# A change to a kernel

A Trainium2 kernel in Tile. Each change is traced through the code before it is run; then its result is given, and at the end why.

## The inputs

From the reference program:

~~~python
kernel_name = 'mk_decoder_postln_d1_seqx_r8_1e11f3'
~~~

The reference program's inputs, by name, type and shape:

~~~text
x: float32 [32, 64, 256]
ctx_512: float32 [32, 64, 64]
L0_attn_memory: float32 [256, 128]
L0_attn_Wq: float32 [1024, 256]
L0_attn_Wk: float32 [1024, 128]
L0_attn_Wv: float32 [1024, 128]
L0_attn_Wo: float32 [256, 1024]
L0_attn_log_beta: float32 [8]
L0_attn_g_state: float32 [256]
L0_attn_b_state: float32 [256]
L0_attn_g_mem: float32 [128]
L0_attn_b_mem: float32 [128]
L0_xattn_Wq: float32 [2048, 256]
L0_xattn_w_kc_q: float32 [16, 128, 192]
L0_xattn_w_kc_kv: float32 [16, 128, 64]
L0_xattn_W_qr: float32 [16, 192, 64]
L0_xattn_W_kr: float32 [16, 64, 64]
L0_xattn_Wo: float32 [256, 2048]
L0_ffn_weight: float32 [256, 256]
L0_ffn_scale_weight: float32 [256]
L0_ffn_bias: float32 [256]
~~~

## The kernel

This version passes the check below.

~~~python
from contextlib import ExitStack
import numpy as np
import concourse.bass as bass
import concourse.tile as tile
from concourse import mybir
from concourse.masks import make_identity
from concourse._compat import with_exitstack
F32 = mybir.dt.float32
AF = mybir.ActivationFunctionType
ALU = mybir.AluOpType
AX = mybir.AxisListType
PSUM = bass.MemoryType.PSUM
P = 128
NT = 2048
D = 256
NPAIR = NT // (2 * P)
H = 8
N = 256
MD = 128
STEPS = 3
NEWTON = 7
XG = 8
DC = 64
EPS = 1e-5
TOP = 8
NS = D + H
SLACK = 1e-3
STREAMS = 3
GUESS = (-0.472, 2.806)
@with_exitstack
def decoder_kernel(ctx: ExitStack, tc: tile.TileContext, t: dict, out: bass.AP):
    nc = tc.nc
    const = ctx.enter_context(tc.tile_pool(name="const", bufs=1))
    ps_s = ctx.enter_context(tc.tile_pool(name="ps_s", bufs=3, space=PSUM))
    ps_t = ctx.enter_context(tc.tile_pool(name="ps_t", bufs=2, space=PSUM))
    ps_m = ctx.enter_context(tc.tile_pool(name="ps_m", bufs=2, space=PSUM))
    ps_o = ctx.enter_context(tc.tile_pool(name="ps_o", bufs=1, space=PSUM))
    nc.scalar.add_instruction(
        mybir.InstLoadActFuncSet(
            name=nc.get_next_instruction_name(), engine=mybir.EngineType.Activation, ins=[], outs=[], act_func_set_id=6
        )
    )
    ident = const.tile([P, P], F32, name="ident")
    make_identity(nc, ident)
    eps = const.tile([P, 1], F32, name="eps")
    nc.gpsimd.memset(eps, EPS)
    one = const.tile([P, 1], F32, name="one")
    nc.gpsimd.memset(one, 1.0)
    first = const.tile([P, 2 * H, TOP], F32, name="first")
    nc.gpsimd.memset(first, 1.0)
    nc.gpsimd.memset(first[:, :, 0:1], 0.0)
    inv_k = const.tile([P, 1, TOP], F32, name="inv_k")
    rsq_k = const.tile([P, 1, TOP], F32, name="rsq_k")
    for k in range(TOP):
        nc.gpsimd.memset(inv_k[:, :, k : k + 1], 1.0 / (k + 1))
        nc.gpsimd.memset(rsq_k[:, :, k : k + 1], float(1.0 / np.sqrt(k + 1)))
    WK = const.tile([P, 2, H, N], F32, name="WK")
    VK = const.tile([P, 2, H, N], F32, name="VK")
    VO = const.tile([P, 2, H, NS], F32, name="VO")
    B = const.tile([P, 2, XG * P], F32, name="B")
    C = const.tile([P, XG, D], F32, name="C")
    fw = const.tile([P, 2, D], F32, name="fw")
    fb = const.tile([P, D], F32, name="fb")
    gb = const.tile([P, 2, 2], F32, name="gb")
    kvr = const.tile([P, NT // P, DC], F32, name="kvr")
    sums = const.tile([P, NPAIR, STEPS, 2, H], F32, name="sums")
    small = ctx.enter_context(tc.tile_pool(name="small", bufs=4))
    def ln_apply(dst, x2, n):
        st = small.tile([P, 2, 6], F32, tag="ln_st", name="ln_st")
        mv = small.tile([P, 2, 2], F32, tag="ln_mv", name="ln_mv")
        rs = small.tile([P, 2], F32, tag="ln_rs", name="ln_rs")
        tt = small.tile([P, 2], F32, tag="ln_tt", name="ln_tt")
        for j in range(n):
            nc.vector.bn_stats(st[:, j, :], x2[:, j, :])
            nc.vector.bn_aggr(mv[:, j, :], st[:, j, :])
        var = mv[:, 0:n, 1]
        rs, tt = rs[:, 0:n], tt[:, 0:n]
        nc.scalar.activation(rs, var, AF.Ln, bias=eps)
        nc.scalar.activation(rs, rs, AF.Exp, scale=-0.5)
        nc.vector.scalar_tensor_tensor(tt, var, EPS, rs, ALU.add, ALU.mult)
        nc.vector.scalar_tensor_tensor(tt, tt, -0.5, rs, ALU.mult, ALU.mult)
        nc.vector.scalar_tensor_tensor(rs, tt, 1.5, rs, ALU.add, ALU.mult)
        for j in range(n):
            nc.vector.tensor_scalar(
                dst[:, j, :], x2[:, j, :], mv[:, j, 0:1], rs[:, j : j + 1], ALU.subtract, ALU.mult
            )
    with tc.tile_pool(name="aprep", bufs=1) as ap1, tc.tile_pool(name="aload", bufs=3) as ap3:
        mem = ap1.tile([P, 2, MD], F32, name="mem")
        nc.sync.dma_start(mem, t["memory"].rearrange("(c p) d -> p c d", p=P))
        gbm = ap1.tile([P, 2], F32, name="gbm")
        nc.sync.dma_start(gbm[:, 0:1], t["g_mem"].rearrange("(p o) -> p o", o=1))
        nc.sync.dma_start(gbm[:, 1:2], t["b_mem"].rearrange("(p o) -> p o", o=1))
        hb = ap1.tile([P, H], F32, name="hb")
        nc.sync.dma_start(hb, t["log_beta"].partition_broadcast(P))
        for c in range(2):
            nc.scalar.dma_start(gb[:, c, 0:1], t["g_state"][c * P : (c + 1) * P].rearrange("(p o) -> p o", o=1))
            nc.scalar.dma_start(gb[:, c, 1:2], t["b_state"][c * P : (c + 1) * P].rearrange("(p o) -> p o", o=1))
        nc.scalar.activation(hb, hb, AF.Exp)
        nc.vector.tensor_scalar_mul(hb, hb, 0.5)
        mz = ap1.tile([P, 2, MD], F32, name="mz")
        ln_apply(mz, mem, 2)
        mnT = ap1.tile([P, N], F32, name="mnT")
        pt = ps_t.tile([P, 4, P], F32, tag="pt", name="pt_mem")
        for c in range(2):
            nc.tensor.transpose(pt[:, c, :], mz[:, c, :], ident)
        nc.vector.tensor_scalar(
            mnT, pt[:, 0:2, :].rearrange("p c n -> p (c n)"), gbm[:, 0:1], gbm[:, 1:2], ALU.mult, ALU.add
        )
        nc.gpsimd.memset(VO[:, :, :, D:NS], 0.0)
        for h in range(H):
            nc.gpsimd.memset(VO[:, :, h, D + h : D + h + 1], 1.0)
            wqv = ap3.tile([P, D + MD], F32, tag="wqv", name=f"wqv{h}")
            wk = ap3.tile([P, MD], F32, tag="wk", name=f"wk{h}")
            wo = ap3.tile([P, D], F32, tag="wo", name=f"wo{h}")
            rows = slice(h * P, (h + 1) * P)
            nc.sync.dma_start(wqv[:, 0:D], t["Wq"][rows, :])
            nc.sync.dma_start(wk, t["Wk"][rows, :])
            nc.sync.dma_start(wqv[:, D : D + MD], t["Wv"][rows, :])
            nc.sync.dma_start(wo, t["WoT"][rows, :])
            pg = ps_s.tile([P, 512], F32, tag="ps", name=f"pg{h}")
            nc.tensor.matmul(pg[:, 0 : D + MD], wk, wqv, start=True, stop=True)
            gp = ap3.tile([P, D + MD], F32, tag="gp", name=f"gp{h}")
            nc.scalar.copy(gp, pg[:, 0 : D + MD])
            pr = ps_m.tile([P, 512], F32, tag="pm", name=f"pr{h}")
            nc.tensor.matmul(pr[:, 0:N], gp[:, D : D + MD], mnT, start=True, stop=True)
            nc.tensor.matmul(pr[:, N : N + D], wqv[:, D : D + MD], wo, start=True, stop=True)
            ru = ap3.tile([P, N + D], F32, tag="ru", name=f"ru{h}")
            nc.scalar.activation(ru[:, 0:N], pr[:, 0:N], AF.Copy, scale=hb[:, h : h + 1])
            nc.scalar.copy(ru[:, N : N + D], pr[:, N : N + D])
            pk = ps_s.tile([P, 2, N], F32, tag="ps", name=f"pk{h}")
            for c in range(2):
                nc.tensor.matmul(pk[:, c, :], gp[:, c * P : (c + 1) * P], mnT, start=True, stop=True)
            nc.vector.tensor_scalar_mul(WK[:, :, h, :], pk, hb[:, h : h + 1])
            for c in range(2):
                last = small.tile([P, 1], F32, tag="last", name="last")
                pv = ps_m.tile([P, 512], F32, tag="pm", name=f"pv{h}_{c}")
                nc.tensor.matmul(pv, mnT[:, c * P : (c + 1) * P], ru, start=True, stop=True)
                nc.scalar.activation(last, pv[:, N - 1 : N], AF.Identity, scale=-1.0, bias=one)
                nc.vector.tensor_scalar(VK[:, c, h, :], pv[:, 0:N], last, None, ALU.add)
                nc.scalar.copy(VO[:, c, h, 0:D], pv[:, N : N + D])
        cs = ap1.tile([P, 2, DC], F32, tag="cs", name="cs")
        kv = ap1.tile([P, NT // P, DC], F32, tag="kv", name="kv")
        nc.gpsimd.dma_start(cs, t["rope"])
        nc.gpsimd.dma_start(kv, t["kv"].rearrange("(i p) d -> p i d", p=P))
        nc.gpsimd.dma_start(fw, t["fwT"].rearrange("(c p) o -> p c o", p=P))
        fs = ap1.tile([P, D], F32, name="fs")
        nc.gpsimd.dma_start(fs, t["fscale"].partition_broadcast(P))
        nc.gpsimd.dma_start(fb, t["fbias"].partition_broadcast(P))
        for c in range(2):
            nc.gpsimd.tensor_mul(fw[:, c, :], fw[:, c, :], fs)
        half = DC // 2
        wide = [P, NT // P, half]
        rot = ap1.tile([P, NT // P, DC], F32, tag="rot", name="rot")
        for a, b in ((0, half), (half, 0)):
            nc.gpsimd.tensor_mul(
                rot[:, :, a : a + half],
                kv[:, :, b : b + half],
                cs[:, 1:2, a : a + half].to_broadcast(wide),
            )
        nc.gpsimd.tensor_mul(kvr, kv, cs[:, 0:1, :].to_broadcast([P, NT // P, DC]))
        nc.gpsimd.tensor_add(kvr, kvr, rot)
    xload = ctx.enter_context(tc.tile_pool(name="xload", bufs=1))
    xp = ctx.enter_context(tc.tile_pool(name="xp", bufs=STREAMS + 1))
    wk2 = ctx.enter_context(tc.tile_pool(name="wk2", bufs=2))
    c4 = ctx.enter_context(tc.tile_pool(name="c4", bufs=4))
    sp = ctx.enter_context(tc.tile_pool(name="sp", bufs=STREAMS * H + 3))
    wp = ctx.enter_context(tc.tile_pool(name="wp", bufs=4))
    rp = ctx.enter_context(tc.tile_pool(name="rp", bufs=4))
    tp = ctx.enter_context(tc.tile_pool(name="tp", bufs=STREAMS))
    def prepare():
        for g in range(XG):
            wq = xload.tile([P, 2, D], F32, tag="xwq", name=f"xwq{g}")
            wc = xload.tile([96, 2, 2, P], F32, tag="xwc", name=f"xwc{g}")
            wr = xload.tile([64, 2, 192], F32, tag="xwr", name=f"xwr{g}")
            wkr = xload.tile([64, 2, DC], F32, tag="xwkr", name=f"xwkr{g}")
            wkv = xload.tile([P, 2, DC], F32, tag="xwkv", name=f"xwkv{g}")
            wo = xload.tile([P, 2, D], F32, tag="xwo", name=f"xwo{g}")
            rows = slice(g * 2 * P, (g + 1) * 2 * P)
            nc.sync.dma_start(wr, t["W_qrT"][g])
            nc.sync.dma_start(wkr, t["W_krT"][g])
            nc.sync.dma_start(wc, t["w_kc_qT"][g])
            nc.sync.dma_start(wq, t["xWq"][rows, :].rearrange("(h k) i -> k h i", k=P))
            nc.sync.dma_start(wkv, t["w_kc_kv"][2 * g : 2 * g + 2].rearrange("h k d -> k h d"))
            nc.sync.dma_start(wo, t["xWoT"][rows, :].rearrange("(h k) o -> k h o", k=P))
            pe = ps_m.tile([P, 512], F32, tag="pm", name=f"pe{g}")
            for h in range(2):
                for c in range(2):
                    at = (2 * h + c) * DC
                    nc.tensor.matmul(
                        pe[0:96, at : at + DC], wr[:, h, c * 96 : (c + 1) * 96], wkr[:, h, :], start=True, stop=True
                    )
            e_sb = xload.tile([96, 4, DC], F32, tag="xe", name=f"xe{g}")
            nc.scalar.copy(e_sb, pe[0:96, 0 : 4 * DC].rearrange("p (a d) -> p a d", d=DC))
            pf = ps_m.tile([P, 512], F32, tag="pm", name=f"pf{g}")
            for h in range(2):
                for c in range(2):
                    nc.tensor.matmul(
                        pf[:, h * DC : (h + 1) * DC], wc[:, h, c, :], e_sb[:, 2 * h + c, :], start=(c == 0), stop=(c == 1)
                    )
            f_sb = xload.tile([P, 2, DC], F32, tag="xf", name=f"xf{g}")
            nc.scalar.copy(f_sb, pf[:, 0 : 2 * DC].rearrange("p (a d) -> p a d", d=DC))
            pb = ps_m.tile([P, 512], F32, tag="pm", name=f"pb{g}")
            for c in range(2):
                for h in range(2):
                    at = (2 * c + h) * DC
                    nc.tensor.matmul(
                        pb[:, at : at + DC], wq[:, h, c * P : (c + 1) * P], f_sb[:, h, :], start=True, stop=True
                    )
            nc.vector.tensor_copy(
                B[:, :, g * P : (g + 1) * P], pb[:, 0 : 2 * P].rearrange("p (c d) -> p c d", d=P)
            )
            pc = ps_m.tile([P, 512], F32, tag="pm", name=f"pc{g}")
            for h in range(2):
                nc.tensor.matmul(pc[h * DC : (h + 1) * DC, 0:D], wkv[:, h, :], wo[:, h, :], start=True, stop=True)
            nc.scalar.copy(C[:, g, :], pc[:, 0:D])
            yield 8
    ROWS = 2 * H
    def row(name):
        return small.tile([P, ROWS], F32, tag=name, name=name)
    def scores(top, at, operands):
        ps = ps_s.tile([P, 2, N], F32, tag="ps", name="ps")
        for k in range(2):
            left, right = operands(k)
            for c in range(2):
                nc.tensor.matmul(ps[:, k, :], left[:, c, :], right[:, c, :], start=(c == 0), stop=(c == 1))
        s = sp.tile([P, 2, N], F32, tag="s", name="s")
        nc.scalar.copy(s, ps)
        for k in range(2):
            nc.vector.max(top[:, at + k, :], s[:, k, :])
        return s
    def guess(top):
        x1 = top[:, :, 0:1]
        y = tp.tile([P, ROWS, TOP], F32, tag="t_y", name="t_y")
        nc.vector.tensor_tensor(y, top, x1.to_broadcast([P, ROWS, TOP]), ALU.subtract)
        y2 = tp.tile([P, ROWS, TOP], F32, tag="t_y2", name="t_y2")
        nc.vector.tensor_mul(y2, y, y)
        m = tp.tile([P, ROWS, TOP], F32, tag="t_m", name="t_m")
        flat = lambda a: a.rearrange("p r k -> p (r k)")
        nc.vector.tensor_tensor_scan(flat(m), flat(first), flat(y), 0.0, ALU.mult, ALU.add)
        q = tp.tile([P, ROWS, TOP], F32, tag="t_q", name="t_q")
        nc.vector.tensor_tensor_scan(flat(q), flat(first), flat(y2), 0.0, ALU.mult, ALU.add)
        yield 0.8
        c1 = y2
        nc.vector.tensor_tensor(c1, m, inv_k.to_broadcast([P, ROWS, TOP]), ALU.mult)
        nc.vector.tensor_mul(m, m, c1)
        nc.vector.tensor_sub(m, m, q)
        nc.vector.tensor_scalar(m, m, 1.0, 1e-12, ALU.add, ALU.max)
        nc.scalar.activation(m, m, AF.Ln)
        nc.scalar.activation(m, m, AF.Exp, scale=0.5)
        yield 1.6
        nc.vector.tensor_tensor(m, m, rsq_k.to_broadcast([P, ROWS, TOP]), ALU.mult)
        nc.vector.tensor_sub(m, c1, m)
        nc.vector.tensor_tensor(m, m, y, ALU.min)
        tau = small.tile([P, ROWS, 1], F32, tag="tau8", name="tau8")
        nc.vector.tensor_reduce(tau, m, AX.X, ALU.max)
        d = row("d8")
        nc.vector.tensor_sub(d, y[:, :, TOP - 1], tau[:, :, 0])
        e = row("e8")
        nc.vector.tensor_scalar(e, d, GUESS[1], GUESS[0], ALU.mult, ALU.add)
        nc.vector.scalar_tensor_tensor(e, e, 0.0, d, ALU.max, ALU.mult)
        a = row("a0")
        nc.vector.scalar_tensor_tensor(a, tau[:, :, 0], -1.0, e, ALU.mult, ALU.subtract)
        yield 1.6
        return a
    def evaluate(s, bias, st):
        for j in range(2):
            for hp in range(H // 2):
                r = rp.tile([P, N, 2], F32, tag="r", name="r")
                for k in range(2):
                    at = j * H + 2 * hp + k
                    nc.scalar.activation(r[:, :, k], s[j][hp][:, k, :], AF.Relu, bias=bias[:, at : at + 1])
                nc.vector.bn_stats(st[:, j * (H // 2) + hp, :], r.rearrange("p n k -> p (n k)"))
                yield 0.8
    def norm(st):
        mean, m2 = st[:, :, 1:5:3], st[:, :, 2:6:3]
        f = small.tile([P, ROWS // 2, 2], F32, tag="f", name="f")
        nc.vector.scalar_tensor_tensor(f, mean, float(N), mean, ALU.mult, ALU.mult)
        nc.vector.tensor_add(f, f, m2)
        return mean, f
    def pairs(a):
        return a.rearrange("p (a k) -> p a k", k=2)
    def slope(mean, f, a):
        g = row("g")
        nc.vector.tensor_mul(pairs(g), mean, pairs(a))
        nc.vector.reciprocal(g, g)
        nc.vector.tensor_mul(pairs(g), f, pairs(g))
        lf = row("lf")
        nc.scalar.activation(pairs(lf), f, AF.Ln)
        e = row("e")
        nc.vector.scalar_tensor_tensor(e, lf, -1.0 / (2 * N), g, ALU.mult, ALU.mult)
        return g, e
    def threshold(s, top):
        x1 = top[:, :, 0]
        a = yield from guess(top)
        b = row("b")
        nc.vector.tensor_sub(b, a, x1)
        st = small.tile([P, ROWS // 2, 6], F32, tag="st", name="st")
        yield from evaluate(s, b, st)
        mean, f = norm(st)
        g0, e0 = slope(mean, f, a)
        yield 0.7
        ex = row("ex")
        nc.scalar.activation(ex, e0, AF.Exp)
        a1 = row("a1")
        nc.vector.tensor_mul(a1, a, ex)
        b = row("b")
        nc.vector.tensor_sub(b, a1, x1)
        w = row("w")
        nc.vector.scalar_tensor_tensor(w, e0, 1e-20, g0, ALU.add, ALU.mult)
        nc.vector.reciprocal(w, w)
        yield 0.7
        st = small.tile([P, ROWS // 2, 6], F32, tag="st", name="st")
        yield from evaluate(s, b, st)
        mean, f = norm(st)
        g1, e1 = slope(mean, f, a1)
        yield 0.7
        c = row("c")
        nc.vector.tensor_sub(c, g0, g1)
        nc.vector.tensor_mul(c, c, w)
        nc.vector.scalar_tensor_tensor(c, c, 0.5, e1, ALU.mult, ALU.mult)
        nc.vector.tensor_scalar(c, c, 0.5, -0.5, ALU.min, ALU.max)
        nc.vector.scalar_tensor_tensor(c, c, 1.0, e1, ALU.subtract, ALU.mult)
        h = row("h")
        nc.vector.scalar_tensor_tensor(h, c, 0.5, c, ALU.mult, ALU.mult)
        nc.vector.tensor_sub(h, h, c)
        nc.vector.scalar_tensor_tensor(h, h, 1.0, a1, ALU.add, ALU.mult)
        b = row("b")
        nc.vector.tensor_sub(b, h, x1)
        yield 1.4
        return b
    def threshold_long(s, top):
        x1 = top[:, :, 0]
        b = row("b")
        nc.vector.tensor_scalar(b, x1, -1.0, 1.0, ALU.mult, ALU.add)
        for it in range(NEWTON):
            st = small.tile([P, ROWS // 2, 6], F32, tag="st", name="st")
            yield from evaluate(s, b, st)
            mean, f = norm(st)
            d = row("d")
            rm = row("rm")
            nc.vector.reciprocal(pairs(rm), mean)
            if it == NEWTON - 1:
                nc.vector.tensor_scalar(pairs(d), f, 1.0, 0.5, ALU.subtract, ALU.mult)
            else:
                nc.scalar.activation(pairs(d), f, AF.Ln)
                nc.scalar.activation(d, d, AF.Exp, scale=0.5)
                nc.vector.tensor_sub(pairs(d), f, pairs(d))
            nc.vector.scalar_tensor_tensor(d, d, -1.0 / N, rm, ALU.mult, ALU.mult)
            new = row("b")
            nc.vector.tensor_add(new, b, d)
            b = new
            yield 1.0
        return b
    def weights(s, b, at):
        wT = wp.tile([P, 2, 2, P], F32, tag="wT", name="wT")
        for k in range(2):
            nc.vector.tensor_scalar(s[:, k, :], s[:, k, :], b[:, at + k : at + k + 1], 0.0, ALU.add, ALU.max)
        pt = ps_t.tile([P, 4, P], F32, tag="pt", name="pt_w")
        for k in range(2):
            for c in range(2):
                nc.tensor.transpose(pt[:, 2 * k + c, :], s[:, k, c * P : (c + 1) * P], ident)
        nc.scalar.activation(wT.rearrange("p h c n -> p (h c) n"), pt, AF.Square)
        return wT
    def transpose_pair(x2, name):
        pt = ps_t.tile([P, 4, P], F32, tag="pt", name=name)
        for c in range(2):
            for j in range(2):
                nc.tensor.transpose(pt[:, 2 * c + j, :], x2[:, j, c * P : (c + 1) * P], ident)
        return pt.rearrange("p (c j) n -> p c (j n)", c=2)
    def cross_tile(i, j, xT, y):
        kvd = wk2.tile([P, 2, DC], F32, tag="kvd", name="kvd")
        nc.gpsimd.tensor_copy(kvd, kvr[:, i : i + 1, :].to_broadcast([P, 2, DC]))
        bd = wk2.tile([P, 2, P], F32, tag="bd", name="bd")
        nc.gpsimd.memset(bd, 0.0)
        pt = ps_t.tile([P, 4, P], F32, tag="pt", name="pt_kv")
        nc.tensor.transpose(pt[:, 0, :], kvd.rearrange("p a d -> p (a d)"), ident)
        for a in range(2):
            rows = slice(a * DC, (a + 1) * DC)
            nc.vector.tensor_copy(bd[rows, :, rows], pt[rows, 0, :].rearrange("p (b l) -> p b l", b=2))
        pt = ps_t.tile([P, 4, P], F32, tag="pt", name="pt_bd")
        for b in range(2):
            nc.tensor.transpose(pt[:, b, :], bd[:, b, :], ident)
        kvbd = wk2.tile([P, 2, P], F32, tag="kvbd", name="kvbd")
        nc.scalar.copy(kvbd, pt[:, 0:2, :])
        yT = c4.tile([P, XG, P], F32, tag="c4", name="yT")
        for g in range(2):
            ps = ps_m.tile([P, 4, P], F32, tag="pm", name="py")
            for k in range(4):
                at = (4 * g + k) * P
                for c in range(2):
                    nc.tensor.matmul(
                        ps[:, k, :], B[:, c, at : at + P], xT[:, c, j * P : (j + 1) * P], start=(c == 0), stop=(c == 1)
                    )
            nc.scalar.copy(yT[:, 4 * g : 4 * g + 4, :], ps)
        e = c4.tile([P, 2 * XG, DC], F32, tag="c4", name="e")
        for g in range(2):
            ps = ps_m.tile([P, 4, P], F32, tag="pm", name="px")
            for k in range(4):
                for b in range(2):
                    rows = slice(b * DC, (b + 1) * DC)
                    nc.tensor.matmul(
                        ps[rows, k, :],
                        yT[:, 4 * g + k, rows],
                        bd[:, b, :],
                        start=True,
                        stop=True,
                    )
            psv = ps.rearrange("p k (h l) -> p (k h) l", h=2)
            mx = small.tile([P, 8, 1], F32, tag="xmx", name="xmx")
            nc.vector.tensor_reduce(mx, psv, AX.X, ALU.max)
            nc.vector.tensor_tensor(e[:, 8 * g : 8 * g + 8, :], psv, mx.to_broadcast([P, 8, DC]), ALU.subtract)
        nc.scalar.activation(e, e, AF.Exp)
        sm = small.tile([P, 2 * XG, 1], F32, tag="xsm", name="xsm")
        nc.vector.tensor_reduce(sm, e, AX.X, ALU.add)
        nc.vector.reciprocal(sm, sm)
        nc.gpsimd.tensor_mul(e, e, sm.to_broadcast([P, 2 * XG, DC]))
        yield 6
        ef = e.rearrange("p h l -> p (h l)")
        eT = c4.tile([P, XG, P], F32, tag="c4", name="eT")
        for g in range(2):
            pt = ps_t.tile([P, 4, P], F32, tag="pt", name="pt_e")
            for k in range(4):
                at = (4 * g + k) * P
                nc.tensor.transpose(pt[:, k, :], ef[:, at : at + P], ident)
            nc.scalar.copy(eT[:, 4 * g : 4 * g + 4, :], pt)
        cT = c4.tile([P, XG, P], F32, tag="c4", name="cT")
        for b in range(2):
            cols = slice(b * DC, (b + 1) * DC)
            pc = ps_m.tile([P, XG, DC], F32, tag="pm", name="pctx")
            nc.tensor.matmul(pc, kvbd[:, b, :], eT[:, :, cols], start=True, stop=True)
            nc.vector.tensor_copy(cT[:, :, cols], pc)
        po = ps_m.tile([P, D], F32, tag="pm", name="po_x")
        for g in range(XG):
            nc.tensor.matmul(po, cT[:, g, :], C[:, g, :], start=(g == 0), stop=(g == XG - 1))
        nc.vector.tensor_add(y[:, j, :], po, y[:, j, :])
        yield 6
    xv = t["x"].rearrange("(q j p) d -> q p j d", j=2, p=P)
    ov = out.rearrange("(q j p) d -> q p j d", j=2, p=P)
    HP = H // 2
    ITEMS = [(j, hp) for j in range(2) for hp in range(HP)]
    def pair(q, find):
        y = xp.tile([P, 2, D], F32, tag="x", name=f"x{q}")
        nc.sync.dma_start(y, xv[q])
        z = wk2.tile([P, 2, D], F32, tag="z", name=f"z{q}")
        ln_apply(z, y, 2)
        pt = transpose_pair(z, f"pt_z{q}")
        zT = wk2.tile([P, 2, 2 * P], F32, tag="xT", name=f"zT{q}")
        for c in range(2):
            nc.vector.tensor_scalar(zT[:, c, :], pt[:, c, :], gb[:, c, 0:1], gb[:, c, 1:2], ALU.mult, ALU.add)
        yield 4
        s = [[None] * HP, [None] * HP]
        top = tp.tile([P, ROWS, TOP], F32, tag="top", name="top")
        for j, hp in ITEMS:
            s[j][hp] = scores(
                top, j * H + 2 * hp, lambda k: (zT[:, :, j * P : (j + 1) * P], WK[:, :, 2 * hp + k, :])
            )
            yield 1.8
        for step in range(STEPS):
            b = yield from find(s, top)
            top = tp.tile([P, ROWS, TOP], F32, tag="top", name="top")
            ready = []
            po = None
            for n in range(len(ITEMS) + 1):
                if n < len(ITEMS):
                    j, hp = ITEMS[n]
                    ready.append(weights(s[j][hp], b, j * H + 2 * hp))
                if n == 0:
                    continue
                j, hp = ITEMS[n - 1]
                wT = ready.pop(0)
                if step < STEPS - 1:
                    s[j][hp] = scores(top, j * H + 2 * hp, lambda k: (wT[:, k], VK[:, :, 2 * hp + k, :]))
                    nc.gpsimd.tensor_copy(sums[:, q, step, j, 2 * hp : 2 * hp + 2], s[j][hp][:, :, N - 1])
                else:
                    if hp == 0:
                        po = ps_o.tile([P, NS], F32, tag="po", name="po_a")
                    for k in range(2):
                        for c in range(2):
                            nc.tensor.matmul(
                                po,
                                wT[:, k, c, :],
                                VO[:, c, 2 * hp + k, :],
                                start=(hp == 0 and k == 0 and c == 0),
                                stop=(hp == HP - 1 and k == 1 and c == 1),
                            )
                    if hp == HP - 1:
                        nc.vector.tensor_add(y[:, j, :], po[:, 0:D], y[:, j, :])
                        nc.vector.tensor_copy(sums[:, q, step, j, :], po[:, D:NS])
                yield 2.2
        ln_apply(y, y, 2)
        yield 2
        pt = transpose_pair(y, f"pt_x1{q}")
        xT = wk2.tile([P, 2, 2 * P], F32, tag="xT", name=f"x1T{q}")
        nc.scalar.copy(xT, pt)
        yield 2
        for j in range(2):
            yield from cross_tile(2 * q + j, j, xT, y)
        ln_apply(y, y, 2)
        yield 2
        pt = transpose_pair(y, f"pt_x2{q}")
        xT = wk2.tile([P, 2, 2 * P], F32, tag="xT", name=f"x2T{q}")
        nc.scalar.copy(xT, pt)
        for j in range(2):
            nc.gpsimd.tensor_add(y[:, j, :], y[:, j, :], fb)
            po = ps_m.tile([P, D], F32, tag="pm", name="po_f")
            for c in range(2):
                nc.tensor.matmul(po, xT[:, c, j * P : (j + 1) * P], fw[:, c, :], start=(c == 0), stop=(c == 1))
            nc.vector.tensor_add(y[:, j, :], po, y[:, j, :])
        o = wk2.tile([P, 2, D], F32, tag="z", name=f"o{q}")
        ln_apply(o, y, 2)
        nc.sync.dma_start(ov[q], o)
        yield 4
    def run(find, others):
        queue = list(range(NPAIR))
        running = [[18.0 * i, i, pair(queue.pop(0), find)] for i in range(STREAMS)]
        running += [[0.0, STREAMS + i, g] for i, g in enumerate(others)]
        while running:
            turn = min(running)
            try:
                turn[0] += next(turn[2])
            except StopIteration:
                if queue and turn[1] < STREAMS:
                    turn[2] = pair(queue.pop(0), find)
                else:
                    running.remove(turn)
    run(threshold, [prepare()])
    flat = sums.rearrange("p q s j h -> p (q s j h)")
    far = tp.tile([P, NPAIR * STEPS * ROWS], F32, tag="far", name="far", bufs=1)
    good = small.tile([P, 1], F32, tag="good", name="good")
    nc.vector.tensor_scalar(far, flat, 1.0 - SLACK, None, ALU.is_ge)
    nc.vector.scalar_tensor_tensor(far, flat, 1.0 + SLACK, far, ALU.is_le, ALU.mult)
    nc.vector.tensor_reduce(good, far, AX.X, ALU.add)
    pn = ps_m.tile([1, 1], F32, tag="pm", name="pn")
    nc.tensor.matmul(pn, good, one, start=True, stop=True)
    off = small.tile([1, 1], mybir.dt.int32, tag="off", name="off")
    nc.vector.tensor_scalar(off, pn, P * NPAIR * STEPS * ROWS - 0.5, None, ALU.is_le)
    again = nc.values_load(off[0:1, 0:1], min_val=0, max_val=1, skip_runtime_bounds_check_because="a comparison's result")
    with tc.If(again > 0):
        run(threshold_long, [])
def _arrays(a):
    f = np.ascontiguousarray
    xg = XG
    inv = (1.0 / np.float32(10000.0) ** (np.arange(0, DC, 2, dtype=np.float32) / np.float32(DC))).astype(np.float32)
    ang = np.arange(64, dtype=np.float32)[:, None] * inv[None, :]
    cos = np.repeat(np.cos(ang), 2, axis=-1)
    sin = np.repeat(np.sin(ang), 2, axis=-1)
    sin = np.concatenate([-sin[:, : DC // 2], sin[:, DC // 2 :]], axis=-1)
    rope = np.tile(np.stack([cos, sin], axis=1), (2, 1, 1)).astype(np.float32)
    return {
        "x": f(a["x"]).reshape(NT, D),
        "kv": f(a["ctx_512"]).reshape(NT, DC),
        "memory": f(a["L0_attn_memory"]),
        "Wq": f(a["L0_attn_Wq"]),
        "Wk": f(a["L0_attn_Wk"]),
        "Wv": f(a["L0_attn_Wv"]),
        "WoT": f(a["L0_attn_Wo"].T),
        "log_beta": f(a["L0_attn_log_beta"]),
        "g_state": f(a["L0_attn_g_state"]),
        "b_state": f(a["L0_attn_b_state"]),
        "g_mem": f(a["L0_attn_g_mem"]),
        "b_mem": f(a["L0_attn_b_mem"]),
        "xWq": f(a["L0_xattn_Wq"]),
        "w_kc_qT": f(a["L0_xattn_w_kc_q"].reshape(xg, 2, P, 2, 96).transpose(0, 4, 1, 3, 2)),
        "w_kc_kv": f(a["L0_xattn_w_kc_kv"]),
        "W_qrT": f(a["L0_xattn_W_qr"].reshape(xg, 2, 192, DC).transpose(0, 3, 1, 2)),
        "W_krT": f(a["L0_xattn_W_kr"].reshape(xg, 2, DC, DC).transpose(0, 3, 1, 2)),
        "xWoT": f(a["L0_xattn_Wo"].T),
        "fwT": f(a["L0_ffn_weight"].T),
        "fscale": f(a["L0_ffn_scale_weight"]),
        "fbias": f(a["L0_ffn_bias"]),
        "rope": f(rope),
    }
def kernel(**inputs):
    import concourse.bacc as _bacc
    from concourse.bass_utils import run_bass_kernel_spmd as _run
    nc = _bacc.Bacc("TRN2", target_bir_lowering=False, num_devices=1)
    arrays, args = {}, {}
    for name, a in _arrays({k: np.asarray(v) for k, v in inputs.items()}).items():
        arrays[f"in_{name}_dram"] = a
        args[name] = nc.dram_tensor(f"in_{name}_dram", a.shape, mybir.dt.from_np(a.dtype), kind="ExternalInput").ap()
    out = nc.dram_tensor("out_0_dram", (NT, D), F32, kind="ExternalOutput").ap()
    with tile.TileContext(nc) as tc:
        decoder_kernel(tc, args, out)
    r = _run(nc, [arrays], core_ids=[0])
    return np.asarray(r.results[0]["out_0_dram"]).reshape(32, 64, D)
~~~

## The check

Each version is built for the chip and then run in the instruction-level simulator with its race detector on. The run must end, and the outputs must be finite and agree with the reference within bounds. A version can fail by a data race, a semaphore race, a deadlock, NaN or inf, wrong values, a read of memory that it has not written, or a refusal by the build. The simulator fills memory that was never written with NaN and refuses most reads of bytes that still belong to an earlier tile. Tile gives a tile its slot at its first write; tiles of one tag take their slots in the order in which the code first writes them, while other ready work may be reordered; a deadlock over slots is found when the kernel is built. The race detector takes semaphore waits and drains, with what follows from them, as order. Queue order serves between TensorE's matmuls and transposes, except in the row-tile case below; on another engine it does not order a compute instruction's write after an earlier compute instruction's read, whatever the distance. It also counts as data races, when nothing orders them, two engines on one PSUM bank and 32-partition quadrant, reads included; two matmuls from different row tiles of one tiling mode into one bank and quadrant; and two Pool instructions in which different Q7 cores both read or both write the same 16 partitions, the cores being counted from each operand's start partition. A wait on an engine's compute instruction covers its earlier compute instructions. Most reads of SBUF or PSUM bytes last written under another tensor's name are refused, padding included.

## Change 1, to the kernel above

~~~diff
--- before.py
+++ after.py
@@ -18,7 +18,7 @@
 N = 256
 MD = 128
 STEPS = 3
-NEWTON = 7
+NEWTON = 10
 XG = 8
 DC = 64
 EPS = 1e-5
@@ -26,6 +26,8 @@
 NS = D + H
 SLACK = 1e-3
 STREAMS = 3
+OFFSET = 18.0
+SPREAD = 1.0
 GUESS = (-0.472, 2.806)
 @with_exitstack
 def decoder_kernel(ctx: ExitStack, tc: tile.TileContext, t: dict, out: bass.AP):
@@ -160,9 +162,9 @@
         nc.gpsimd.tensor_mul(kvr, kv, cs[:, 0:1, :].to_broadcast([P, NT // P, DC]))
         nc.gpsimd.tensor_add(kvr, kvr, rot)
     xload = ctx.enter_context(tc.tile_pool(name="xload", bufs=1))
-    xp = ctx.enter_context(tc.tile_pool(name="xp", bufs=STREAMS + 1))
+    xp = ctx.enter_context(tc.tile_pool(name="xp", bufs=STREAMS + 3))
     wk2 = ctx.enter_context(tc.tile_pool(name="wk2", bufs=2))
-    c4 = ctx.enter_context(tc.tile_pool(name="c4", bufs=4))
+    c4 = ctx.enter_context(tc.tile_pool(name="c4", bufs=3))
     sp = ctx.enter_context(tc.tile_pool(name="sp", bufs=STREAMS * H + 3))
     wp = ctx.enter_context(tc.tile_pool(name="wp", bufs=4))
     rp = ctx.enter_context(tc.tile_pool(name="rp", bufs=4))
@@ -438,7 +440,7 @@
     ov = out.rearrange("(q j p) d -> q p j d", j=2, p=P)
     HP = H // 2
     ITEMS = [(j, hp) for j in range(2) for hp in range(HP)]
-    def pair(q, find):
+    def pair(q, find, after):
         y = xp.tile([P, 2, D], F32, tag="x", name=f"x{q}")
         nc.sync.dma_start(y, xv[q])
         z = wk2.tile([P, 2, D], F32, tag="z", name=f"z{q}")
@@ -487,6 +489,8 @@
                         nc.vector.tensor_add(y[:, j, :], po[:, 0:D], y[:, j, :])
                         nc.vector.tensor_copy(sums[:, q, step, j, :], po[:, D:NS])
                 yield 2.2
+        after.append(rest(q, y))
+    def rest(q, y):
         ln_apply(y, y, 2)
         yield 2
         pt = transpose_pair(y, f"pt_x1{q}")
@@ -510,20 +514,28 @@
         ln_apply(o, y, 2)
         nc.sync.dma_start(ov[q], o)
         yield 4
-    def run(find, others):
+    def run(find, other):
         queue = list(range(NPAIR))
-        running = [[18.0 * i, i, pair(queue.pop(0), find)] for i in range(STREAMS)]
-        running += [[0.0, STREAMS + i, g] for i, g in enumerate(others)]
-        while running:
-            turn = min(running)
+        done = []
+        now = [OFFSET * i for i in range(STREAMS)] + [0.0]
+        work = [pair(queue.pop(0), find, done) for i in range(STREAMS)] + [other]
+        while True:
+            i = min((t, i) for i, t in enumerate(now) if work[i])[1] if any(work) else None
+            if i is None:
+                break
             try:
-                turn[0] += next(turn[2])
+                took = next(work[i])
+                if i == STREAMS and not (other and work[i] is other):
+                    took *= SPREAD / (1 + len(done)) if any(work[:STREAMS]) else 1.0
+                now[i] += took
             except StopIteration:
-                if queue and turn[1] < STREAMS:
-                    turn[2] = pair(queue.pop(0), find)
-                else:
-                    running.remove(turn)
-    run(threshold, [prepare()])
+                work[i] = None
+                if i < STREAMS and queue:
+                    work[i] = pair(queue.pop(0), find, done)
+            if work[STREAMS] is None and done:
+                work[STREAMS] = done.pop(0)
+                now[STREAMS] = max(now[STREAMS], now[i])
+    run(threshold, prepare())
     flat = sums.rearrange("p q s j h -> p (q s j h)")
     far = tp.tile([P, NPAIR * STEPS * ROWS], F32, tag="far", name="far", bufs=1)
     good = small.tile([P, 1], F32, tag="good", name="good")
@@ -536,7 +548,7 @@
     nc.vector.tensor_scalar(off, pn, P * NPAIR * STEPS * ROWS - 0.5, None, ALU.is_le)
     again = nc.values_load(off[0:1, 0:1], min_val=0, max_val=1, skip_runtime_bounds_check_because="a comparison's result")
     with tc.If(again > 0):
-        run(threshold_long, [])
+        run(threshold_long, None)
 def _arrays(a):
     f = np.ascontiguousarray
     xg = XG
~~~

### Trace

1. The hunks in order.
- `NEWTON` goes from 7 to 10. This is the trip count of `threshold_long`, used only under `tc.If`.
- `OFFSET = 18.0` and `SPREAD = 1.0` are Python numbers.
- `xp` goes from 4 to 6 slots (tag `x`). `c4` goes from 4 to 3 slots (tag `c4`: yT, e, eT, cT).
- `pair` is cut after the attention steps. Its tail becomes `rest(q, y)`, appended to `after`.
- `run` has three stream entries plus one serial entry, which runs `prepare()` first and then the queued `rest` generators. The calls pass `prepare()` and `None`.

2. Space. An `x` tile is 2*256*4 = 2048 bytes per partition, so two more slots add 4096. A `c4` tile is 8*128*4 = 4096 bytes (e is 16*64*4, the same), so one slot fewer removes 4096. The net is zero, and PSUM pools stay at 3+2+2+1 = 8 banks. Space closes.

3. The Python of `run`. Does any `rest` get lost, or does the loop fail with `None`? Live generators are truthy, so `if work[i]` skips only `None`. `after.append(rest(q, y))` runs in the same `next` that raises StopIteration, and the same trip then reaches `if work[STREAMS] is None and done:`. When a `rest` ends, the same test takes the next one. `break` comes only when all four entries are `None`, at which point `done` is empty. All eight tails run. With `other=None`, `not (other and ...)` is true, which only scales the time. Closed.

4. Who writes B and C before `rest` reads them? `prepare()` holds entry 3 until it is exhausted, so no `rest` is traced before all eight groups are written. Under the If, both already exist. `fw`, `fb` and `kvr` come from the preparation block. Closed by `if work[STREAMS] is None and done:`.

5. Virtual times are needed for the slot questions. `threshold` yields 4.0 + 6.4 + 0.7 + 0.7 + 6.4 + 0.7 + 1.4 = 20.3. A step adds 8*2.2 = 17.6, giving 37.9. A pair takes 4 + 14.4 + 3*37.9 = 132.1. `prepare` takes 64. A `rest` takes 2+2+24+2+4 = 34 at most, since the factor `SPREAD / (1 + len(done))` never exceeds 1.
Pairs 0, 1, 2 start at 0, 18, 36. Pairs 3, 4, 5 start at 132.1, 150.1, 168.1. Pairs 6 and 7 start at 264.2 and 282.2.

6. Tag `x`. Is x6 written in code order while six earlier tiles still have uses to come? That would be a deadlock: z6 precedes o0 in tag `z`, while x0 needs o0's reads. Rest 0 starts at 132.1. At 150.1 `done` holds one, and it ends near 160.1. Rest 1 follows at once, then rest 2; even unscaled, 132.1 + 3*34 = 234.1 < 264.2. At pair 6 the tiles still in use are those of pairs 3, 4 and 5 at most, so slots are free. For x7 at 282.2, rest 3 may be in progress and there are still fewer than six. Closed.

7. Tag `c4` with three slots. Only one `rest` is active, so one `cross_tile` at a time uses them. yT takes slot 0, e slot 1, eT slot 2. cT needs slot 0, whose last readers are the `px` matmuls, traced before `e`'s exp. The second tile's yT needs e, last read by the `pt_e` transposes; its e needs eT, last read by `pctx`; its eT needs the first cT, last read by `po_x`. Each release stands earlier in code than the write that needs it, and Tile supplies the waits. The single entry prevents three `cross_tile` generators from interleaving. Closed.

8. Tag `xT`, two slots (zT, x1T, x2T). Do new pairs now put three in use together? zT lives from a pair's start to its last `scores`, traced 4 + 7*1.8 = 16.6 later. Starts are 18 apart: zT3 covers 132.1 to 148.7, zT4 150.1 to 166.7, zT5 168.1 to 184.7. Never two zT together. The rest entry has x1T from 134.1 to the second cross tile's `py` matmuls at 148.1. x2T is written and fully read in one uninterrupted piece at about 158.1. The next x1T comes after that. At most one zT plus one rest tile: two. Closed by the spacing 18 > 16.6.

9. Tag `po`, one slot, held across yields from `if hp == 0` to `if hp == HP - 1`. For stream i the pieces are traced from 114.5 + 18i to 129.9 + 18i (n = 1 to n = 8). The next stream begins at 132.5 or later. The second round shifts all three by 132.1: 246.6 onward, against 150.5 + 15.4 = 165.9. No overlap. Closed.

10. Other shared tags. `top`, `t_y`, `t_y2`, `t_m`, `t_q` hold at most one per stream, three slots. In the last step `top` is never written, so it takes no slot. `sp`: eight per stream is 24 of 27, and a replacement is written only after the old tile's `weights`. `g` keeps g0 and briefly g1: streams 0 and 2 are 36 apart, which is 1.9 out of phase modulo 37.9, while g0 and g1 coexist for 0.7. That is three at most, against four slots. In the second round every stream shifts equally, so this repeats. When one stream has advanced a pair while another has not, the shift modulo 37.9 is 18.4: pair 3's find starts at 150.5, when pair 2 has just ended its last find. Closed. `wT` leaves one pending per stream and adds one, within four. kvd, bd, kvbd, xmx, xsm belong to the single `rest`.

11. The If branch. `threshold_long` yields 10*7.4 = 74, so a pair takes 18.4 + 3*91.6 = 293.2. Starts remain 18 apart, so steps 6, 8 and 9 hold as before: the three tails need at most 102 of the 293.2. `b` and `new` coexist for one stream only, four at most. `it == NEWTON - 1` still selects the last trip's formula, now at `it == 9`; extra iterations refine an already small `d`. `reciprocal(mean)` needs a positive mean; the early guess starts with a largest entry of 1, which keeps a positive sum along Newton's path. Closed.

12. Do data order or races change? `y` passes from `pair` to `rest` as the same tile, so dependencies follow it. `po[:, 0:D]` is added into `y` before the append. No instruction, engine, operand or partition range is altered; only trace order is. PSUM banks of different pools remain distinct tiles, and the Trainium skill states that two engines on one bank and quadrant collide, which Tile's per-tile tracking serialises here. The final `sums` read comes after `run`, so all columns are written. Closed.

13. Weighing. No fault was found in values, space or order. The riskiest place is slot pressure: `c4` at three and `xT` at two, with pairs starting while tails are pending. It closes on `work[STREAMS] = done.pop(0)`, which admits one tail at a time, and on the 18-unit spacing kept by every round. Since at each first write in code order a slot is already released by earlier code, the build should find no cycle. The forecast is a pass.

Verdict before the run: it passes the check (chance of passing: 90 in 100).

### Result

The version passed the check.

## Why change 1 passed

A near version deadlocked:

~~~text
DeadlockException: Deadlock detected!
Tile x6_6573 (needed by I-6574, InstDMACopy from kernel.py::445) is waiting for a slot of tag 'x' of pool 'xp' (bufs=6); all of that tag's slots are held by x0_468, x1_675, x2_960, x3_3192, x4_3547, x5_3957.
Tile zT5_3980 (needed by I-3981, InstTensorScalarPtr from kernel.py::451) is waiting for a slot of tag 'xT' of pool 'wk2' (bufs=2); all of that tag's slots are held by x1T0_3426, x1T1_3830.
Tile kvd_5658 (needed by I-5659, InstTensorCopy from kernel.py::374) is waiting for a slot of tag 'kvd' (without tag= or offset=, a tile's tag is its name) of pool 'wk2' (bufs=2); all of that tag's slots are held by kvd_4499, kvd_5162.
[cut]
~~~

From that version to this one (the hunks that bear on the fault; one other is left out):

~~~diff
--- before.py
+++ after.py
@@ -28,5 +28,5 @@
 STREAMS = 3
 OFFSET = 18.0
-SPREAD = 5.0
+SPREAD = 1.0
 GUESS = (-0.472, 2.806)
 @with_exitstack
@@ -515,23 +515,26 @@
         nc.sync.dma_start(ov[q], o)
         yield 4
-    def run(find, others):
+    def run(find, other):
         queue = list(range(NPAIR))
         done = []
-        running = [[OFFSET * i, i, pair(queue.pop(0), find, done), 1.0] for i in range(STREAMS)]
-        running += [[0.0, STREAMS + i, g, 1.0] for i, g in enumerate(others)]
-        made = 100
-        while running:
-            turn = min(running)
+        now = [OFFSET * i for i in range(STREAMS)] + [0.0]
+        work = [pair(queue.pop(0), find, done) for i in range(STREAMS)] + [other]
+        while True:
+            i = min((t, i) for i, t in enumerate(now) if work[i])[1] if any(work) else None
+            if i is None:
+                break
             try:
-                turn[0] += next(turn[2]) * turn[3]
+                took = next(work[i])
+                if i == STREAMS and not (other and work[i] is other):
+                    took *= SPREAD / (1 + len(done)) if any(work[:STREAMS]) else 1.0
+                now[i] += took
             except StopIteration:
-                if queue and turn[1] < STREAMS:
-                    turn[2] = pair(queue.pop(0), find, done)
-                else:
-                    running.remove(turn)
-            while done:
-                running.append([turn[0], made, done.pop(), SPREAD])
-                made += 1
-    run(threshold, [prepare()])
+                work[i] = None
+                if i < STREAMS and queue:
+                    work[i] = pair(queue.pop(0), find, done)
+            if work[STREAMS] is None and done:
+                work[STREAMS] = done.pop(0)
+                now[STREAMS] = max(now[STREAMS], now[i])
+    run(threshold, prepare())
     flat = sums.rearrange("p q s j h -> p (q s j h)")
     far = tp.tile([P, NPAIR * STEPS * ROWS], F32, tag="far", name="far", bufs=1)
~~~

The place most likely to break was slots held by several tails at once. `rest` shares `xT` and `kvd` (two slots each) and `c4` (now three), while new pairs also take `xT` and `x`. The rule, from the code and the message: a tile's first write waits for a slot, and if all of that tag's slots are held by tiles whose release depends on instructions that must themselves come after that write, by data or by any tag's order, the build finds a cycle.

The passing version keeps one tail active: `work[STREAMS] = done.pop(0)` runs only when `work[STREAMS] is None`, oldest first, and `took *= SPREAD / (1 + len(done))` never stretches a tail.

The near version appended every finished tail to `running` and multiplied its yields by `SPREAD = 5.0`. A tail of at most 34 units became up to 170, while pairs end 18 apart, so three tails overlapped. Its message fits: `xT` held by x1T0 and x1T1 while zT5 waits; `kvd` full; all six `x` slots held by x0 to x5 while x6 waits. x0 could not be released because tail 0 had not finished. The message is cut, so the full cycle is likely, not printed. Which of the two differences sufficed alone is not run.

On a chip. No chip run of this version is shown, and a pass in the simulator leaves that open.

The trace in hindsight. The forecast was right. Steps 6 to 8 decided it: one tail at a time, and zT never overlapping another zT.

Step 10 holds on a recount: 132.1 - 3*37.9 = 18.4, pair 3's find starts at 132.1 + 18.4 = 150.5, and pair 2's last find runs from 36 + 18.4 + 75.8 = 130.2 to 150.5, so the two only meet.

Step 12 is false where it says that no instruction is altered and only trace order is: `NEWTON = 10` adds three trips of `threshold_long` in each of its calls under the `tc.If`, as steps 1 and 11 say, and the `xp` and `c4` slot counts change too.

Step 11 leans on an argument about Newton's sign that no line prints, and whether the check's data enters the `tc.If` is not shown. The build's pass settles the slot doubts for both calls of `run`.

To carry over. When a generator's tail is split off and rescheduled, count how many tails can be live at once against the slots of every tag they share with each other and with newly started work.
